# A change to a kernel

A Trainium2 kernel in raw Bass. Each change is traced through the code before it is run; then its result is given, and at the end why.

## The inputs

From the reference program:

~~~python
kernel_name = 'mk_recurrent_d4_jaxref_r8_984bf0'
~~~

The reference program's inputs, by name, type and shape:

~~~text
L0_attn_x: float32 [1, 2048, 128]
L0_attn_Wq: float32 [128, 128]
L0_attn_bq: float32 [128]
L0_attn_Wk: float32 [128, 128]
L0_attn_bk: float32 [128]
L0_attn_Wv: float32 [128, 128]
L0_attn_bv: float32 [128]
L0_attn_Wo: float32 [128, 128]
L0_attn_bo: float32 [128]
L0_ffn_weight: float32 [128, 128]
L0_ffn_aux_weight1: float32 [128, 128]
L0_ffn_aux_weight2: float32 [128, 128]
L0_ffn_bias: float32 [128]
L1_attn_Wq: float32 [128, 128]
L1_attn_bq: float32 [128]
L1_attn_Wk: float32 [128, 128]
L1_attn_bk: float32 [128]
L1_attn_Wv: float32 [128, 128]
L1_attn_bv: float32 [128]
L1_ffn_router_weight: float32 [32, 128]
L1_ffn_e_score_bias: float32 [32]
L1_ffn_gate_up_proj: float32 [32, 128, 128]
L1_ffn_down_proj: float32 [32, 128, 64]
L1_ffn_shared_gate_w: float32 [128, 128]
L1_ffn_shared_up_w: float32 [128, 128]
L1_ffn_shared_down_w: float32 [128, 128]
L2_attn_W_qkv: float32 [384, 128]
L2_attn_b_qkv: float32 [384]
L2_ffn_Wg: float32 [128, 24]
L2_ffn_W1: float32 [24, 128, 512]
L2_ffn_b1: float32 [24, 512]
L2_ffn_W2: float32 [24, 512, 128]
L2_ffn_b2: float32 [24, 128]
L2_ffn_ln_hid_w: float32 [4, 512]
L2_ffn_ln_hid_b: float32 [4, 512]
L2_ffn_ln_out_w: float32 [128]
L2_ffn_ln_out_b: float32 [128]
L3_attn_qw: float32 [128, 128]
L3_attn_kw: float32 [128, 128]
L3_attn_vw: float32 [128, 128]
L3_attn_ow: float32 [128, 128]
L3_ffn_Wr: float32 [128, 8]
L3_ffn_br: float32 [8]
L3_ffn_W1: float32 [8, 128, 512]
L3_ffn_b1: float32 [8, 512]
L3_ffn_W2: float32 [8, 512, 128]
L3_ffn_b2: float32 [8, 128]
~~~

## The kernel

This version passes the check below. Parts that the changes do not touch are left out, as marked.

~~~python
from contextlib import ExitStack
import concourse.bass as bass
import numpy as np
from concourse import mybir
F32, BF16, I32 = mybir.dt.float32, mybir.dt.bfloat16, mybir.dt.int32
ALU, ACT, AX = mybir.AluOpType, mybir.ActivationFunctionType, mybir.AxisListType
T = 2048
D = 128
P = 128
NT = T // P
BLK = 512
NB = T // BLK
TPB = BLK // P
HEADS = 16
HD = D // HEADS
PARTS = 3
PRODUCTS = (3, 3, 1)
STK = sum(PRODUCTS) * HD
HALF = 64
# ... lines 20 to 30 left out
        self.engine, self.sem, self.n = engine, sem, 0
# ... lines 32 to 35 left out
class Stage:
# ... lines 37 to 40 left out
    def __exit__(self, *said):
        done = self.ctx.__exit__(*said)
# ... lines 43 to 45 left out
    def sb(self, name, shape, dt=F32):
        return self.ctx.enter_context(self.nc.sbuf_tensor(f"{self.tag}_{name}", list(shape), dt))
    def ps(self, name, shape, dt=F32):
        return self.ctx.enter_context(self.nc.psum_tensor(f"{self.tag}_{name}", list(shape), dt))
    def sem(self, name):
        sem = self.nc.alloc_semaphore(f"{self.tag}_{name}")
        self.sems.append(sem)
        return sem
# ... lines 54 to 62 left out
def load_constants(nc, K, A):
    with Stage(nc, "load") as S:
# ... lines 65 to 70 left out
        def _(sp):
            for dst, src in first:
                sp.dma_start(dst, src).then_inc(loaded, 16)
            for dst, n in ((K.squares, "squares"), (K.narrow, "narrow")):
                sp.dma_start(dst[:], A[n]).then_inc(K.weights_loaded, 16)
# ... lines 76 to 78 left out
        def _(dve):
# ... lines 80 to 86 left out
            dve.tensor_copy(K.ident_low[:, :], K.ident[HALF:P, :]).then_inc(made, 1)
            dve.tensor_scalar(K.neg_below_low[:, :], masks[HALF:P, 1, :], NEG, None, ALU.mult).then_inc(made, 1)
class Norm:
    def __init__(self, K, S, layer, pT):
        self.K, self.layer, self.pT = K, layer, pT
        self.mv = S.sb("norm_mv", [P, NT, 2])
        self.var, self.rstd, self.tmp = (S.sb(f"norm_{n}", [P, NT]) for n in ("var", "rstd", "tmp"))
        self.order, self.normed, self.turned, self.kept = (
            S.sem(f"norm_{n}") for n in ("order", "normed", "turned", "kept"))
    def act(self, act):
        for c in range(NB):
            act.wait_ge(self.turned, c + 1)
            act.activation(self.K.xnT[:, c * BLK:(c + 1) * BLK], self.pT[:, c % 2, :], ACT.Copy).then_inc(self.kept, 1)
    def dve(self, dve):
        K, mv = self.K, self.mv
# ... lines 102 to 111 left out
        for t in range(NT):
            dve.tensor_scalar(K.xn[:, t, :], K.x[:, t, :], mv[:, t, 0:1], self.rstd[:, t:t + 1],
                              ALU.subtract, ALU.mult).then_inc(self.normed, 1)
    def pe_turn(self, pe, c):
        if c >= 2:
            pe.wait_ge(self.kept, c - 1)
# ... lines 118 to 121 left out
    def pe(self, pe, block):
        for c in range(NB + 1):
            if c < NB:
                self.pe_turn(pe, c)
            if c >= 1:
                pe.wait_ge(self.kept, c)
                block(c - 1)
class Top1Routing:
    def __init__(self, nc, K, S, logits_bank, places_bank):
        E, SH = L3_E, [P, NT, L3_E]
        self.K = K
# ... lines 133 to 139 left out
        self.routed, self.exp_ready, self.exped, self.order, self.picked, self.located, self.counted = (
            S.sem(f"route_{n}") for n in ("routed", "exp_ready", "exped", "order", "picked", "located", "counted"))
# ... lines 142 to 160 left out
    def dve_step(self, dve, i):
        K, E, SH = self.K, L3_E, [P, NT, L3_E]
# ... lines 163 to 182 left out
        if i == 2:
# ... lines 184 to 186 left out
            chain(dve.scalar_tensor_tensor(cand, hit, float(4 * E), iota, ALU.mult, ALU.add))
# ... lines 188 to 190 left out
        if i == 3:
            dve.wait_ge(self.located, 1)
            chain(dve.tensor_copy(self.count[:, :, :], self.counts))
            for e in range(E):
                last = dve.tensor_tensor_scan(self.through[:, :, e], self.count[:, :, e], self.none[:, :], 0.0,
                                              ALU.add, ALU.add)
            chain(last)
        if i == 4:
# ... lines 199 to 203 left out
            chain(dve.tensor_tensor_scan(self.end[:, :], self.tiles_of[:, :], self.none[:, 0:E], 0.0, ALU.add, ALU.add))
            chain(dve.tensor_tensor(self.start[:, :], self.end[:, :], self.tiles_of[:, :], ALU.subtract))
        if i == 5:
            chain(dve.tensor_tensor(base, self.through[:, :, :], self.count[:, :, :], ALU.subtract))
            chain(dve.scalar_tensor_tensor(base, self.start[:, :].unsqueeze(1).broadcast_to(SH), float(P), base,
                                           ALU.mult, ALU.add))
            dve.tensor_tensor(base, base, self.within, ALU.add).then_inc(self.counted, 1)
# ... lines 211 to 216 left out
            SB = [P, L3_TILES, E]
            chain(dve.tensor_tensor(self.behind[:, :, :], K.iota[:, 0:L3_TILES].unsqueeze(2).broadcast_to(SB),
                                    self.end[:, :].unsqueeze(1).broadcast_to(SB), ALU.is_ge))
            chain(dve.reduce_sum(self.expert[:, :], self.behind[:, :, :], AX.X))
            chain(dve.tensor_scalar(self.expert[:, :], self.expert[:, :], float(E - 1), None, ALU.min))
            dve.tensor_copy(K.tile_expert[:, :], self.expert[:, :])
# ... lines 223 to 229 stand in the diff
        pv = S.ps("pv", [P, 2, BLK])
        norm = Norm(K, S, layer, pv)
        swp = S.sb("swp", [P, 2, BLK]) if rope else None
# ... lines 233 to 240 stand in the diff
        ones_in = S.sem("ones_in")
# ... lines 242 to 254 stand in the diff
                sp.dma_start(dst, src).then_inc(sem, 16)
            if rope:
                sp.wait_ge(K.rope_loaded, 32)
            for dst, src, sem in loads:
                sp.dma_start(dst, src).then_inc(sem, 16)
            for w in range(2):
                for a, done in enumerate((hi, mid, lo)):
                    sp.wait_ge(done, NB * (w + 1))
# ... lines 263 to 278 stand in the diff
                w, b = divmod(n, NB)
                cols = slice(b * BLK, (b + 1) * BLK)
                if n == 0:
                    pe.wait_ge(K.weights_loaded, WEIGHT_LOADS)
                    if rope:
                        pe.wait_ge(scaled_q, 2)
                if n >= 4:
                    pe.wait_ge(whole, n - 3)
                mm = pe.matmul(pq[:, n % 4, :], w_qk[w], K.xnT[:, cols], start=True, stop=True)
                if rope:
                    if n >= 2:
                        pe.wait_ge(whole, n - 1)
                    mm = pe.matmul(ps_swap[:, n % 2, :], w_swapped[w], K.xnT[:, cols], start=True, stop=True)
                mm.then_inc(projected, 1)
                if rope and n == PLACES_AT:
                    routing.pe_places(pe)
            early = 2 if rope else NB
            norm.pe(pe, lambda b: project(b) if b < early else None)
            if rope:
                routing.pe_logits(pe)
            for n in range(early, N):
                project(n)
            if rope:
                pe.wait_ge(routing.counted, 1)
            for t in range(NT if rope else 0):
                if t % TPB == 0 and t >= 2 * TPB:
                    pe.wait_ge(vkept, t // TPB - 1)
                mm = pe.matmul(pv[:, t // TPB % 2, t % TPB * P:(t % TPB + 1) * P], K.xnT[:, t * P:(t + 1) * P],
                               wv, start=True, stop=True)
                if t % TPB == TPB - 1:
                    mm.then_inc(vproj, 1)
# ... lines 310 to 312 left out
        def _(act):
            if rope:
                act.wait_ge(K.weights_loaded, WEIGHT_LOADS)
                for i, w in enumerate((wq, rope[0])):
                    act.mul(scaled[:, i, :], w, scale).then_inc(scaled_q, 1)
            norm.act(act)
            if not rope:
                act.wait_ge(K.weights_loaded, WEIGHT_LOADS)
                act.mul(bias[:, :], bq, scale).then_inc(scaled_q, 1)
                act.wait_ge(scaled_q, 1)
            for n in range(N + 1):
                w, b = divmod(n, NB)
# ... lines 325 to 342 stand in the diff
                for c in range(NB):
# ... lines 344 to 355 stand in the diff
                w, b = divmod(n, NB)
                cols = slice(b * BLK, (b + 1) * BLK)
                dve.wait_ge(projected, n + 1)
                chain(dve.tensor_tensor(swp[:, n % 2, :], ps_swap[:, n % 2, :], rope[3][:, cols], ALU.mult))
                if n >= 4:
                    dve.wait_ge(hi, n - 3)
                chain(dve.tensor_tensor(full[:, n % 4, :], pq[:, n % 4, :], rope[2][:, cols], ALU.mult))
                dve.tensor_tensor(full[:, n % 4, :], full[:, n % 4, :], swp[:, n % 2, :], ALU.add).then_inc(whole, 1)
            if rope:
                turn(0)
            for n in range(N + 1):
                if rope and n + 1 < N:
                    turn(n + 1)
                if n < N:
                    w, b = divmod(n, NB)
# ... lines 371 to 384 stand in the diff
                            routing.dve_step(dve, i)
def query_loads(K, h):
    yield 0, 2 * PARTS * HD, K.parts[0][h].rearrange("a d t -> (a d) t").unsqueeze(0).broadcast_to([2, PARTS * HD, T])
    yield 2 * PARTS * HD, STK, K.parts[0][h, 0]
def key_loads(K, h):
    for part, n in enumerate(PRODUCTS):
        at = sum(PRODUCTS[:part]) * HD
        yield at, at + n * HD, K.parts[1][h, part].unsqueeze(0).broadcast_to([n, HD, T])
def first_queries(K, causal):
# ... lines 394 to 404 stand in the diff
    runs = []
    if causal:
        units = [[piece(u, b) for b in range(NB)] for u in range(4)]
        units += [[piece(u + 8, 3, True)] + [piece(u, b) for b in (1, 2, 3)] for u in range(4, 8)]
        units += [[piece(u, 3, True), piece(u, 2, True), piece(u + 1, 2), piece(u + 1, 3)] for u in (8, 10)]
    else:
        units = [[piece(u, b) for b in range(NB)] for u in range(NT)]
    for i in range(NT):
        hi = (i + 1) * P if causal else T
        blocks = [(b, min(BLK, hi - b * BLK)) for b in range(NB) if b * BLK < hi]
        each = 1 if causal else 2
        for k in range(0, len(blocks), each):
            runs.append((i, blocks[k:k + each], causal and k + each >= len(blocks)))
    return units, runs
def attention_heads(nc, K, layer, causal, scatter=None, spread=()):
    units, runs = causal_plan(causal)
    NU, ITEMS = len(units), len(runs)
    chunks = [(u, k) + piece for u, pieces in enumerate(units) for k, piece in enumerate(pieces)]
    NC = len(chunks)
    first_chunk = [NB * u for u in range(NU + 2)]
    ROUND = 3
    SLACK = 2
    LEAD = SLACK + (ITEMS * 2 // 5 if causal else ITEMS // 4)
    EVEN = 550
    FILLED, RING, SUMS = (3, 3, 2) if causal else (4, 3, 1)
    before = [sum(len(blocks) for _, blocks, _ in runs[:j]) for j in range(ITEMS + 1)]
    BLOCKS = before[-1]
    load = [EVEN + sum(c1 - c0 for _, _, c0, c1, _ in pieces) for pieces in units]
    upto = [round(ITEMS * sum(load[:u]) / sum(load)) for u in range(NU + 1)]
# ... lines 434 to 438 left out
    with Stage(nc, f"heads{layer}") as S:
        qs = [K.first_q] + [S.sb(f"qs{i}", [P, T], BF16) for i in range(1, ROUND)]
        ks = [K.first_k] + [S.sb(f"ks{i}", [P, T], BF16) for i in range(1, ROUND)]
# ... lines 442 to 446 left out
        left, warm = S.sb("left", [P, NT]), S.sb("warm", [P, 1])
        if causal:
# ... lines 449 to 454 left out
        preset, scored, exped, filled, taken, splitting, split, rows_in, v_in, used, ot_kept, zeroed = (
            S.sem(n) for n in ("preset", "scored", "exped", "filled", "taken", "splitting", "split", "rows_in", "v_in",
                               "used", "ot_kept", "zeroed"))
        v_preset, masked_set = S.sem("v_preset"), S.sem("masked_set")
        feed = None if causal else FirstFeedForward(K, S, pS, probs)
        divide = None if causal else Denominators(K, S, ot[(HEADS - 1) % ROUND][:, 0, :])
        ones_set = [None] + [S.sem(f"ones_set{i}") for i in range(1, ROUND)]
        stacked = [K.first_loaded[causal]] + [S.sem(f"stacked{i}") for i in range(1, ROUND)]
# ... lines 463 to 469 stand in the diff
            for h in range(HEADS):
                one_head(h // ROUND, h % ROUND)
        def exists(p, c):
            return not isinstance(p, int) or ROUND * p + c < HEADS
        def place(p, c, n):
            return n + (1 if n >= TURN_AT and exists(p, c + 1) else 0)
        def load_stacks(p, c):
            h = ROUND * p + c
            for half in (0, HALF):
                for row, end, src in query_loads(K, h):
                    yield qs[c % ROUND][half + row:half + end, :], src, stacked[c % ROUND]
                for row, end, src in key_loads(K, h):
                    yield ks[c % ROUND][half + row:half + end, :], src, stacked[c % ROUND]
        def split_max(queue, g):
            queue.wait_ge(splitting, 4 * g + 1)
            if g > 0:
                queue.wait_ge(rows_in, 16 * PARTS * g)
            queue.tensor_copy(max_parts[:, 0, :], neg_max[:, :]).then_inc(splitting, 1)
            queue.wait_ge(splitting, 4 * g + 2)
            queue.tensor_tensor(left[:, :], neg_max[:, :], max_parts[:, 0, :], ALU.subtract).then_inc(splitting, 1)
            queue.wait_ge(splitting, 4 * g + 3)
            queue.tensor_copy(max_parts[:, 1, :], left[:, :]).then_inc(splitting, 1)
            queue.wait_ge(splitting, 4 * g + 4)
            queue.tensor_tensor(max_parts[:, 2, :], left[:, :], max_parts[:, 1, :], ALU.subtract).then_inc(split, 1)
        def store_sums(queue, h, c, stored):
            for b in range(NB):
                queue.dma_start(K.head_out[h, :, b * BLK:(b + 1) * BLK], ot[c][b * 32:b * 32 + HD + 1, 0, :])\
                     .then_inc(stored, 16)
            for k, b in SECOND:
                queue.dma_start(K.head_more[h, :, (b - 2) * BLK:(b - 1) * BLK], ot[c][k * 32:k * 32 + HD + 1, 1, :])\
                     .then_inc(stored, 16)
        LAST = HEADS - 1
        def store_last(queue, turn):
            queue.wait_ge(ot_kept, LAST + 2)
            kept = ot[LAST % ROUND]
# ... lines 505 to 507 left out
            for dst, src in pieces[turn::2]:
                queue.dma_start(dst, src).then_inc(last_stored, 16)
        @block.sync
        def _(sp):
# ... lines 512 to 515 left out
            def one_head(p, c):
                if exists(p, c + 2):
                    for i, (dst, src, sem) in enumerate(load_stacks(p, c + 2)):
                        sp.wait_ge(scored, EVENTS * (ROUND * p + c) + 2 + 2 * i)
                        sp.dma_start(dst, src).then_inc(sem, 16)
# ... lines 521 to 525 left out
                for dst, src, sem in spread[ROUND * p + c:ROUND * p + c + 1]:
                    sp.dma_start(dst, src).then_inc(sem, 16)
            sp.wait_ge(ones_set[1], 1)
            for dst, src, sem in load_stacks(0, 1):
                sp.dma_start(dst, src).then_inc(sem, 16)
# ... lines 531 to 544 left out
        def _(pool):
            def take_v(p, c):
# ... lines 547 to 549 left out
                pool.tensor_copy(vh[c % ROUND][:, :, 0:HD], K.v[:, :, bass.ds(h * HD, HD)]).then_inc(v_in, 1)
            def one_head(p, c):
# ... lines 552 to 559 left out
                if not causal and exists(p, c + 1):
# ... lines 561 to 571 left out
            for i in range(1, ROUND):
                pool.memset(ks[i][HALF // 2:HALF, :], 1.0).then_inc(ones_set[i], 1)
                pool.wait_ge(ones_set[i], 1)
            for i in range(ROUND):
                pool.memset(vh[i][:, :, HD:VW], 0.0).then_inc(zeroed, 1)
            pool.wait_ge(zeroed, ROUND)
            for i in range(ROUND):
                pool.memset(vh[i][:, :, HD:HD + 1], 1.0).then_inc(v_preset, 1)
# ... lines 580 to 583 left out
            if not causal:
# ... lines 585 to 587 left out
        def _(pe):
            def bank_of(c, j, k):
                return (BLOCKS * c + before[j] + k) % FILLED
            def fill(p, c, j):
                n = BLOCKS * (ROUND * p + c) + before[j + 1]
                i, blocks, _ = runs[j]
# ... lines 594 to 599 stand in the diff
                    rows = slice(HALF, HALF + STK)
                    mm = pe.matmul(pM[:, bank_of(c, j, k), 0:w], qs[c % ROUND][rows, i * P:(i + 1) * P],
                                   ks[c % ROUND][rows, b * BLK:b * BLK + w], start=True, stop=True)
                mm.then_inc(filled, 1)
            def turn(p, c, event):
                e, slot = event
# ... lines 606 to 610 left out
            def score_chunk(p, c, n):
# ... lines 612 to 619 left out
                diag = causal and c0 == u * P
                rows, mask = slice(0, STK + PARTS), slice(0, HALF)
# ... lines 622 to 679 left out
        def _(act):
# ... lines 681 to 685 left out
            def keep_sums(h):
                act.wait_ge(used, NU * (h + 1) + 2)
                act.activation(ot[h % ROUND][:, 0, :], pO[:, 0, :], ACT.Copy).then_inc(ot_kept, 1)
# ... lines 689 to 712 left out
        def _(dve):
            def take(p, c, j):
# ... lines 715 to 717 left out
                at = [(BLOCKS * c + before[j] + k) % FILLED for k in range(len(blocks))]
                if not causal:
                    both = pM[:, at[0]:at[0] + 2, :]
                    dve.reduce_max(run_max[:, i, blocks[0][0] // 2:blocks[0][0] // 2 + 1], both.rearrange("p k c -> p (k c)"),
                                   AX.X).then_inc(taken, 2)
                else:
                    for (b, w), bank in zip(blocks, at):
                        if masked:
                            if BLOCKS * g + before[j] > TPB:
                                dve.wait_ge(taken, BLOCKS * g + before[j] - TPB + 1)
                            dve.tensor_tensor_reduce(masked_out[:, i % TPB, 0:w], pM[:, bank, 0:w], mask_end[:, BLK - w:BLK], 1.0,
                                                     LOWEST, ALU.add, ALU.max, run_max[:, i, b:b + 1]).then_inc(taken, 1)
                            continue
                        dve.reduce_max(run_max[:, i, b:b + 1], pM[:, bank, 0:w], AX.X).then_inc(taken, 1)
                if j < ITEMS - 1:
                    return
                dve.wait_ge(taken, BLOCKS * (g + 1))
# ... lines 735 to 769 left out
class FirstFeedForward:
    STEPS = 4 * NB
    def __init__(self, K, S, ring, probs):
        self.K, self.ring, self.probs = K, ring, probs
        self.ffn, self.ffn_kept, self.tanhed, self.gate_kept, self.bias_gated = (
            S.sem(n) for n in ("ffn", "ffn_kept", "tanhed", "gate_kept", "bias_gated"))
    def pe_step(self, pe, m):
        K, ring = self.K, self.ring.shape[1]
# ... lines 778 to 782 left out
        cols = slice(b * BLK, (b + 1) * BLK)
# ... lines 784 to 786 left out
        else:
            still, w, bias = ((self.probs[1], K.w["L0_ffn_aux_weight2"], K.row["L0_ffn_bias"]),
# ... lines 789 to 795 left out
    def act_all(self, act):
        K, ring = self.K, self.ring.shape[1]
        for m in range(self.STEPS):
            n, b = divmod(m, NB)
            cols = slice(b * BLK, (b + 1) * BLK)
            act.wait_ge(self.ffn, m + 1)
            if n < 2:
                act.activation(self.probs[n][:, cols], self.ring[:, m % ring, :], ACT.Copy).then_inc(self.ffn_kept, 1)
# ... lines 804 to 815 left out
    def pool_gate_bias(self, pool):
        K = self.K
# ... lines 818 to 821 left out
        pool.tensor_tensor(K.x[:, :, :], K.x[:, :, :], K.xn[:, :, :], ALU.add).then_inc(self.bias_gated, 1)
    def pe_done(self, pe):
        pe.wait_ge(self.ffn_kept, self.STEPS)
class Denominators:
    def __init__(self, K, S, last):
        self.K, self.last = K, last
# ... lines 828 to 832 left out
    def sp_others(self, sp):
        K, n, rows = self.K, self.others, slice(0, self.others * HD)
        sp.dma_start(self.packed[rows, :], K.head_out[0:n, HD, :].rearrange("h (c t) -> h c t", c=HD))\
          .then_inc(self.den_in, 16)
        sp.dma_start(K.sums0[rows, :], K.head_out[0:n, 0:HD, :]).then_inc(self.rows_in, 16)
# ... lines 838 to 841 left out
        sp.dma_start(K.inv0[rows, :], K.head_inv[0:n].unsqueeze(1).broadcast_to([n, HD, T])).then_inc(self.rows_in, 16)
    def sp_last(self, sp):
        K, rows = self.K, slice(self.others * HD, P)
# ... lines 845 to 849 left out
    def spread_inverse(self, queue, turn):
        K, rows = self.K, slice(self.others * HD, P)
        queue.wait_ge(self.last_inverted, 1)
# ... lines 853 to 863 left out
def finish_layer0(nc, K):
    with Stage(nc, "finish0") as S:
        sums, inv = K.sums0, K.inv0
        pR = S.ps("pR", [P, NB, BLK])
        scaled, rows, order = (S.sem(n) for n in ("scaled", "rows", "order"))
# ... lines 869 to 880 left out
        def _(dve):
            chain = Chain(dve, order)
            for c in range(NB):
                cols = slice(c * BLK, (c + 1) * BLK)
                dve.wait_ge(K.last_in[c], 32)
                dve.tensor_tensor(sums[:, cols], sums[:, cols], inv[:, cols], ALU.mult).then_inc(scaled, 1)
# ... lines 887 to 896 left out
class Top6Routing:
    def __init__(self, nc, K, A, S):
        E = L1_E
        self.K, self.A = K, A
# ... lines 901 to 906 left out
        (self.routed, self.exp_ready, self.exped, self.order, self.weighed, self.turned, self.comb_kept) = (
            S.sem(f"route_{n}") for n in (
                "routed", "exp_ready", "exped", "order", "weighed", "turned", "comb_kept"))
    def store(self, sp):
        for c in range(2):
            cols = slice(c * T // 2, (c + 1) * T // 2)
            sp.wait_ge(self.comb_kept, c + 1)
            sp.dma_start(self.K.comb1[:, cols], self.combT[:, cols]).then_inc(self.K.comb_stored, 16)
# ... lines 915 to 928 left out
    def dve_keep(self, dve, banks):
        for c in range(2):
            dve.wait_ge(self.turned, c + 1)
            cols = slice(c * T // 2, (c + 1) * T // 2)
            dve.tensor_copy(self.combT[:, cols], banks[0:L1_E, cols]).then_inc(self.comb_kept, 1)
    def dve_step(self, dve, i, bank):
        K, E = self.K, L1_E
        shape = [P, NT, E]
        gates, total, mask, hit = self.gates[:, :, :], self.total[:, :], self.mask[:, :, :], self.hit[:, :, :]
        if i == 0:
# ... lines 939 to 943 left out
            dve.tensor_tensor(self.shifted[:, :, :], logits, self.mx[:, :].unsqueeze(2).broadcast_to(shape),
                              ALU.subtract).then_inc(self.exp_ready, 1)
# ... lines 946 to 976 left out
def attention_row_sums(nc, K, A, layer, wq, wk, wv, bq, bk, bv, loads=()):
    scale = float(np.float32(1.0) / np.sqrt(np.float32(D)))
    with Stage(nc, f"rowsum{layer}") as S:
# ... lines 980 to 985 left out
        (projected, kept, vproj, vkept, scored, maxed, exped, order) = (
            S.sem(n) for n in ("projected", "kept", "vproj", "vkept", "scored", "maxed", "exped", "order"))
# ... lines 988 to 996 left out
        def _(pe):
# ... lines 998 to 1013 left out
            for i in range(NT):
# ... lines 1015 to 1018 left out
                hi = (i + 1) * P
# ... lines 1020 to 1031 left out
        def _(act):
            norm.act(act)
            for n in range(2 * NB):
                w, b = divmod(n, NB)
                act.wait_ge(projected, n + 1)
                act.activation((qT, kT)[w][:, b * BLK:(b + 1) * BLK], pS[w][:, b * BLK:(b + 1) * BLK], ACT.Identity,
                               bias=(bq, bk)[w][:, :]).then_inc(kept, 1)
            for i in range(NT):
                if i == 1:
                    routing.act_exp(act)
                hi = (i + 1) * P
# ... lines 1043 to 1080 left out
def ffn_top6(nc, K):
    with Stage(nc, "top6") as S:
# ... lines 1083 to 1087 left out
        order, opened, gated, mixed, downed, y_kept, y_turned, g_kept, mixing, summing = (S.sem(n) for n in (
# ... lines 1089 to 1215 left out
class Attention2:
    def __init__(self, K, S, banks):
        self.K = K
        self.w_qk, self.b_qk = (K.w["L2_Wq"], K.w["L2_Wk"]), (K.col["L2_bq"], K.col["L2_bk"])
        self.wv, self.bv = K.w["L2_Wv"], K.row["L2_bv"]
        self.scale = float(np.float32(1.0) / np.sqrt(np.float32(D)))
# ... lines 1222 to 1230 left out
            S.sem(n) for n in ("projected", "kept", "vproj", "vkept", "scored", "maxed", "exped", "turned",
                               "turn_kept", "summed", "inverted", "finished", "att_order"))
        self.groups = [i // TPB + 1 for i in ATT_ORDER]
        self.before = [sum(self.groups[:s]) for s in range(NT + 1)]
# ... lines 1235 to 1248 left out
    def act_project(self, act):
        for n in range(2 * NB):
            w, b = divmod(n, NB)
            act.wait_ge(self.projected, n + 1)
            act.activation((self.qT, self.kT)[w][:, b * BLK:(b + 1) * BLK], self.pS[:, b, :], ACT.Identity,
                           bias=self.b_qk[w]).then_inc(self.kept, 1)
# ... lines 1255 to 1261 left out
        K = self.K
# ... lines 1263 to 1314 left out
    def act_exp(self, act, s):
        i = ATT_ORDER[s]
        act.wait_ge(self.maxed, s + 1)
        act.activation(self.probs[s % 2][:, 0:(i + 1) * P], self.scores_row[:, 0:(i + 1) * P], ACT.Exp,
                       bias=self.neg[:, i:i + 1], scale=self.scale, accum_out=self.den[:, i:i + 1])\
# ... lines 1320 to 1341 left out
def layer2(nc, K, A):
    E, H, R, SH = L2_E, L2_H, L2_HALF, [P, NT, L2_E]
    GT = NT // L2_GROUPS
    HALF_TILES = NT // 2
    with Stage(nc, "second") as S:
# ... lines 1347 to 1351 left out
        def part(n):
            return work[:, n * NT * E:(n + 1) * NT * E].rearrange("p (t e) -> p t e", e=E)
        raw, shifted, gates, hit, cand, prod, base = (part(n) for n in range(7))
        chosen, kept = [part(7), part(8)], [part(9), part(10)]
# ... lines 1356 to 1371 left out
        bias, bias_more, sel = S.sb("bias", [R, H + D], BF16), S.sb("bias_more", [R, H + D], BF16), S.sb(
# ... lines 1373 to 1400 left out
        def few_at(j):
            at = j % 2 * L2_AT_ONCE
            return few[:, at:at + L2_AT_ONCE, :]
        X_AT = [0, 1, 2, 3, 4, 5, 6, 7, 4, 5, 6, 7]
        def x_rows_at(j):
            at, rows = X_AT[j], slice(X_AT[j] % 4 * L2_AT_ONCE, (X_AT[j] % 4 + 1) * L2_AT_ONCE)
# ... lines 1407 to 1471 left out
        def _(pe):
# ... lines 1473 to 1504 left out
            def open_tile(n):
                e = n % E
                j, at = divmod(n, L2_AT_ONCE)
# ... lines 1508 to 1520 left out
            for n in range(L2_TILES):
                open_tile(n)
                j, at = divmod(n, L2_AT_ONCE)
# ... lines 1524 to 1563 left out
        def _(act):
# ... lines 1565 to 1576 left out
            for n in range(L2_TILES):
# ... lines 1578 to 1581 left out
                j, at = divmod(n, L2_AT_ONCE)
# ... lines 1583 to 1596 left out
            def keep_y(n):
                j, at = divmod(n, L2_AT_ONCE)
# ... lines 1599 to 1623 left out
        def _(dve):
# ... lines 1625 to 1716 left out
            def combine_out(c):
# ... lines 1718 to 1734 left out
                for t in rows:
                    dve.scalar_tensor_tensor(K.g[:, t, :], y_got[0][:, t, :], rstd[:, t:t + 1], ln_out[:, 1, :],
                                             ALU.mult, ALU.add).then_inc(out_normed, 1)
# ... lines 1738 to 1767 left out
        def _(pool):
# ... lines 1769 to 1776 left out
            def gather(c):
                for t in range(TPB * c, TPB * (c + 1)):
                    if t >= TPB:
                        pool.wait_ge(taken, t - TPB + 1)
# ... lines 1781 to 1830 left out
class Top1Scatter:
    def __init__(self, nc, K):
        self.K, self.scattered = K, nc.alloc_semaphore("scattered3")
        self.listed = nc.alloc_semaphore("listed3")
    def tile(self, pool, t):
        K = self.K
# ... lines 1837 to 1853 left out
        K = self.K
# ... lines 1855 to 1858 left out
def experts_top1(nc, K, out):
    RING, rows, rows_in = L3_RING, K.rows3, K.rows3_in
    with Stage(nc, "experts3") as S:
# ... lines 1862 to 1868 left out
        turned, turn_kept, w1_kept, opened_a, opened_b, rectified_a, rectified_b, closed, kept = (
            S.sem(n) for n in ("turned", "turn_kept", "w1_kept", "opened_a", "opened_b", "rectified_a", "rectified_b",
                               "closed", "kept"))
        sums_in, den_in, inverted, inv_stored, inv_in, scaled, projected, s_kept, order = (
            S.sem(n) for n in ("sums_in", "den_in", "inverted", "inv_stored", "inv_in", "scaled", "projected", "s_kept",
# ... lines 1874 to 1881 left out
        LAST = L3_TILES - 1
        SCALE_AT = 12
# ... lines 1884 to 1898 left out
        def _(pool):
# ... lines 1900 to 1905 left out
            pool.dma_start(sums[:, :], K.head_out[:, 0:HD, :]).then_inc(sums_in, 16)
            pool.dma_start(sums_more[:, :], K.head_more[:, 0:HD, :]).then_inc(sums_in, 16)
            pool.wait_ge(inverted, 1)
            for half in range(2):
                pool.dma_start(K.head_inv[:, half * T // 2:(half + 1) * T // 2].rearrange("h (c t) -> h c t", c=HD // 2),
                               packed[half * P // 2:(half + 1) * P // 2, :]).then_inc(inv_stored, 16)
            pool.wait_ge(inv_stored, 32)
            pool.dma_start(den[:, :], K.head_inv.unsqueeze(1).broadcast_to([HEADS, HD, T])).then_inc(inv_in, 16)
            for k in range(L3_TILES):
                pool.wait_ge(kept, k + 1)
# ... lines 1916 to 1921 left out
        def _(pe):
# ... lines 1923 to 1927 left out
            def open_tile(k):
# ... lines 1929 to 1931 left out
                for f in range(L3_F):
                    bank, done, free = (pA, opened_a, rectified_a) if f < 2 else (pB, opened_b, rectified_b)
# ... lines 1934 to 1937 left out
                    if f % 2 == 1:
                        mm.then_inc(done, 1)
            def close_tile(k):
                e, n = expert(pe, k), k % 2
                if k >= 2:
                    pe.wait_ge(kept, k - 1)
# ... lines 1944 to 1963 left out
            for b in range(NB):
# ... lines 1965 to 1968 left out
                mm.then_inc(projected, 1)
        @block.scalar
        def _(act):
            def keep_turned(k):
# ... lines 1973 to 1975 left out
                act.activation(rowsT[:, k % 2, :], pT[:, k % 2, 0:P], ACT.Copy).then_inc(turn_kept, 1)
            def rectify(k):
# ... lines 1978 to 1981 left out
                for f in range(2):
                    last = act.activation(innerT[:, n, f * P:(f + 1) * P], pA[:, n, f * P:(f + 1) * P], ACT.Relu,
                                          bias=w1[:, n, L3_H + f:L3_H + f + 1])
# ... lines 1985 to 1994 left out
            for b in range(NB):
                act.wait_ge(projected, b + 1)
# ... lines 1997 to 2004 left out
        def _(dve):
# ... lines 2006 to 2024 left out
            def keep_result(k):
                e = expert(dve, k)
                dve.wait_ge(closed, k + 1)
                dve.tensor_tensor(outs[:, k, :], pY[:, k % 2, 0:D], K.b2_3[:, bass.ds(e, 1), :], ALU.add)\
                   .then_inc(kept, 1)
# ... lines 2030 to 2036 left out
            for k in range(L3_TILES):
# ... lines 2038 to 2043 left out
                if SCALE_AT <= k < SCALE_AT + NB:
                    cols = slice((k - SCALE_AT) * BLK, (k - SCALE_AT + 1) * BLK)
# ... lines 2046 to 2050 left out
                    dve.tensor_tensor(sums[:, cols], sums[:, cols], den[:, cols], ALU.mult).then_inc(scaled, 1)
            for c in range(NB):
# ... lines 2053 to 2056 left out
                dve.tensor_tensor(K.x[:, ts, :], K.x[:, ts, :], gate[:, ts, :], ALU.add).then_inc(summed, 1)
# ... lines 2058 to 2064 left out
def recurrent_layers(nc, A, out):
    with ExitStack() as ctx:
        def sb(name, shape, dt=F32):
            return ctx.enter_context(nc.sbuf_tensor(f"k_{name}", list(shape), dt))
        def dram(name, shape, dt=F32):
            return nc.dram_tensor(f"k_{name}_dram", tuple(shape), dt, kind="Internal").ap()
        K = Kept()
        K.x, K.xn, K.s, K.g, K.v = (sb(n, [P, NT, D]) for n in ("x", "xn", "s", "g", "v"))
        K.xnT = sb("xnT", [D, T])
        K.ident = sb("ident", [P, P])
        K.ident_b, K.above_b, K.ones_b, K.neg_above, K.neg_below = (
            sb(n, [P, P], BF16) for n in ("ident_b", "above_b", "ones_b", "neg_above", "neg_below"))
        K.ident_low, K.neg_below_low = (sb(n, [HALF, P], BF16) for n in ("ident_low", "neg_below_low"))
        K.squares = sb("squares", [D, len(SQUARES), D])
        K.w = {n: K.squares[:, i, :] for i, n in enumerate(SQUARES)}
        K.narrow = sb("narrow", [P, sum(NARROW.values())])
        K.col, at = {}, 0
# ... lines 2082 to 2084 left out
        K.iota, K.floor, K.after = K.col["c_iota"], K.col["c_floor"], K.col["c_after"]
        K.wr1, K.wg2, K.wr3 = K.col["wr1"], K.col["wg2"], K.col["wr3"]
        K.sgate1, K.sup1, K.sdown1 = K.w["sgate1"], K.w["sup1"], K.w["sdown1"]
        K.rows_of = sb("rows_of", [P, sum(ROWS.values())])
        K.row, at = {}, 0
# ... lines 2090 to 2092 left out
        K.stats = sb("stats", [P, NT, 6])
        K.coef = sb("coef", [P, 2, NT])
        K.slot_i, K.place_i = sb("slot_i", [P, 2, NT], I32), sb("place_i", [P, 2, NT], I32)
        K.parts = [dram(f"parts{w}", (HEADS, PARTS, HD, T), BF16) for w in range(2)]
        K.head_out = dram("head_out", (HEADS, HD + 1, T))
        slots_x, slots_hid = ([dram(f"{n}{k}", ((L2_SLOTS + T) * w,)) for k in range(2)]
                              for n, w in (("x_slots", D), ("hid_slots", L2_H)))
        K.x_slots, K.hid_slots = ([a.rearrange("(n d) -> n d", d=w) for a in slots]
                                  for slots, w in ((slots_x, D), (slots_hid, L2_H)))
        K.h_slots, K.y_slots = ([dram(f"{n}{k}", (L2_SLOTS, w)) for k in range(2)]
                                for n, w in (("h_slots", L2_H), ("y_slots", D)))
        slots_x3 = dram("x3_slots", (L3_TILES * P * D,))
        K.x3_slots, K.y_tokens = slots_x3.rearrange("(n d) -> n d", d=D), dram("y_tokens", (T + L3_TILES * P, D))
        K.token_of, K.token_ids = dram("token_of", (L3_TILES * P, 1), I32), sb("token_ids", [P, NT], I32)
        K.rows3_in = [nc.alloc_semaphore(f"rows3_in{n}") for n in range(L3_GROUPS)]
        K.slot_token = sb("slot_token", [P, L3_TILES], I32)
        K.head_more = dram("head_more", (HEADS, HD + 1, T // 2))
        K.head_inv = dram("head_inv", (HEADS, T))
        K.last_in = [nc.alloc_semaphore(f"last_in{b}") for b in range(NB)]
        K.sums0, K.inv0 = K.xnT, K.s[:, :, :].rearrange("p t d -> p (t d)")
        K.to_clear = [a[0:n * w].rearrange("(p c) -> p c", p=P) for a, n, w in (
            *((a, L2_SLOTS, D) for a in slots_x), *((a, L2_SLOTS, L2_H) for a in slots_hid),
            (slots_x3, L3_TILES * P, D))]
        K.slot3_i, K.gate = sb("slot3_i", [P, NT], I32), sb("gate", [P, NT])
        K.tile_expert = sb("tile_expert", [P, L3_TILES], I32)
        K.weights_loaded, K.l1_loaded, K.rope_loaded, K.l3_loaded, K.cleared = (
            nc.alloc_semaphore(n) for n in ("weights_loaded", "l1_loaded", "rope_loaded", "l3_loaded", "cleared"))
        K.clears = 16 * (2 + sum(-(-a.shape[1] // CLEAR) for a in K.to_clear))
        with ExitStack() as layer1:
            def sb1(name, shape, dt=F32):
                return layer1.enter_context(nc.sbuf_tensor(f"k_{name}", list(shape), dt))
            K.zeros = sb1("zeros", [P, CLEAR])
            K.comb1, K.comb_stored = dram("comb1", (L1_E, T)), nc.alloc_semaphore("comb_stored")
            K.row_den, K.row_zero, K.row_inv, K.row_weight = (
                sb1(n, [P, NT]) for n in ("row_den", "row_zero", "row_inv", "row_weight"))
# ... lines 2128 to 2134 stand in the diff
            clears = [(a[:, c:min(c + CLEAR, a.shape[1])], K.zeros[:, 0:min(CLEAR, a.shape[1] - c)], K.cleared)
                      for a in K.to_clear for c in range(0, a.shape[1], CLEAR)]
            clears += [(K.token_of, A["c_spare3"], K.cleared), (K.token_ids[:, :], A["c_ids"], K.cleared)]
            attention_heads(nc, K, 0, causal=False, spread=clears)
            first0.close()
            finish_layer0(nc, K)
            loads = [(dst[:], A[n], K.l1_loaded) for dst, n in ((K.gate1, "gate1"), (K.up1, "up1"), (K.down1, "down1"))]
# ... lines 2142 to 2145 left out
        K.w1_3, K.w2_3 = sb("w1_3", [D, L3_E, L3_H + L3_F]), sb("w2_3", [P, L3_E, L3_F, D])
        K.b2_3, K.rows3 = sb("b2_3", [P, L3_E, D]), sb("rows3", [P, L3_TILES, D])
        with ExitStack() as first3:
            K.first_q, K.first_k = (first3.enter_context(nc.sbuf_tensor(f"heads3_{n}_first", [P, T], BF16)) for n in "qk")
            with ExitStack() as rotary:
                K.cos, K.sin = (rotary.enter_context(nc.sbuf_tensor(f"k_{n}", [D, T], F32)) for n in ("cos", "sin"))
                head_projections(nc, K, 3, K.w["L3_attn_qw"], K.w["L3_attn_kw"], K.w["L3_attn_vw"],
                                 rope=(K.w["L3_qw_swapped"], K.w["L3_kw_swapped"], K.cos, K.sin),
                                 first=[(K.cos[:], A["c_cos"], K.rope_loaded), (K.sin[:], A["c_sin"], K.rope_loaded)],
                                 loads=[(dst[:], src, K.l3_loaded) for dst, src in (
                                     (K.w1_3, A["w1_3"]), (K.w2_3, A["w2_3"]),
                                     (K.b2_3, A["L3_ffn_b2"].partition_broadcast(P)))])
            attention_heads(nc, K, 3, causal=True, scatter=Top1Scatter(nc, K))
        experts_top1(nc, K, out)
def constants():
    i, tok = np.arange(P), np.arange(NT)[None, :] * P + np.arange(P)[:, None]
    masks = np.stack([i[None, :] > i[:, None], i[None, :] < i[:, None], np.ones((P, P), bool)], axis=1)
# ... lines 2163 to 2168 left out
    freq = np.arange(T, dtype=f32)[None, :] * (f32(1) / f32(10000) ** (np.arange(0, HD, 2, dtype=f32) / f32(HD)))[:, None]
# ... lines 2170 to 2219 left out
~~~

## The check

Each version is built for the chip and then run in the instruction-level simulator with its race detector on. The run must end, and the outputs must be finite and agree with the reference within bounds. A version can fail by a data race, a semaphore race, a deadlock, NaN or inf, wrong values, a read of memory that it has not written, or a refusal by the build. The simulator fills memory that was never written with NaN and refuses most reads of bytes that still belong to an earlier tile. The race detector takes semaphore waits and drains, with what follows from them, as order. Queue order serves between TensorE's matmuls and transposes, except in the row-tile case below; on another engine it does not order a compute instruction's write after an earlier compute instruction's read, whatever the distance. It also counts as data races, when nothing orders them, two engines on one PSUM bank and 32-partition quadrant, reads included; two matmuls from different row tiles of one tiling mode into one bank and quadrant; and two Pool instructions in which different Q7 cores both read or both write the same 16 partitions, the cores being counted from each operand's start partition. A wait on an engine's compute instruction covers its earlier compute instructions. Most reads of SBUF or PSUM bytes last written under another tensor's name are refused, padding included.

## Change 1, to the kernel above

~~~diff
--- before.py
+++ after.py
@@ -223,7 +223,7 @@
 def head_projections(nc, K, layer, wq, wk, wv=None, bq=None, bk=None, rope=None, first=(), loads=()):
     with Stage(nc, f"proj{layer}") as S:
         scale = float(np.float32(HD) ** np.float32(-0.5))
-        full = S.sb("full", [P, 4, BLK])
+        full = S.sb("full", [P, 4, BLK]) if rope else None
         rest = S.sb("rest", [P, 4, BLK])
         parts = [[S.sb(f"part{w}{a}", [P, T], BF16) for a in range(PARTS)] for w in range(2)]
         pq = S.ps("pq", [P, 4, BLK])
@@ -233,8 +233,8 @@
         ps_swap = S.ps("ps_swap", [P, 2, BLK]) if rope else None
         scaled = S.sb("scaled", [P, 2, D]) if rope else None
         bias = None if rope else S.sb("bias", [P, 1])
-        (projected, vproj, taken, vkept, scaled_q, order, whole, hi, r1, mid, lo) = (
-            S.sem(n) for n in ("projected", "vproj", "taken", "vkept", "scaled_q", "order", "whole", "hi", "r1", "mid",
+        (projected, vproj, vkept, scaled_q, order, whole, hi, r1, mid, lo) = (
+            S.sem(n) for n in ("projected", "vproj", "vkept", "scaled_q", "order", "whole", "hi", "r1", "mid",
                                "lo"))
         stored = [S.sem(f"stored_{n}") for n in "qk"]
         routing = Top1Routing(nc, K, S, pv[:, 0, :], pv[:, 1, :]) if rope else None
@@ -242,13 +242,16 @@
         ROUTE_AT, PLACES_AT = (0, 1, 2, 5, 6, 6, 7, 8), 5
         block = S.block()
         N = 2 * NB
-        whole = whole if rope else taken
+        whole = whole if rope else r1
         w_qk = (scaled[:, 0, :] if rope else wq, wk)
         w_swapped = (scaled[:, 1, :], rope[1]) if rope else None
-        def load_first_queries(queue):
+        def load_first_queries(queue, landed):
             queue.wait_ge(stored[0], 16 * PARTS)
             for dst, src in first_queries(K, bool(rope)):
-                queue.dma_start(dst, src).then_inc(K.first_loaded[bool(rope)], 16)
+                queue.dma_start(dst, src).then_inc(landed[bool(rope)], 16)
+        def load_first_keys(queue, landed, part, half):
+            for dst, src in first_keys(K, parts[1][part], part, half):
+                queue.dma_start(dst, src).then_inc(landed[bool(rope)], 16)
         @block.sync
         def _(sp):
             for dst, src, sem in first:
@@ -263,16 +266,21 @@
                     if w == 1:
                         if a == 0:
                             sp.wait_ge(ones_in, 1)
-                        for dst, src in first_keys(K, parts[1][a], a):
-                            sp.dma_start(dst, src).then_inc(K.first_loaded[bool(rope)], 16)
-                    sp.dma_start(K.parts[w][:, a, :, :], parts[w][a][:, :]).then_inc(stored[w], 16)
-                    if rope and (w, a) == (1, 0):
-                        load_first_queries(sp)
+                        load_first_keys(sp, K.first_loaded, a, 0)
+                    if w == 0 or rope:
+                        sp.dma_start(K.parts[w][:, a, :, :], parts[w][a][:, :]).then_inc(stored[w], 16)
             for w in range(2):
                 sp.wait_ge(stored[w], 16 * PARTS)
+            sp.wait_ge(K.first_loaded[bool(rope)], 16 * (sum(PRODUCTS) + (0 if rope else 4)))
         @block.gpsimd
         def _(pool):
             pool.memset(K.first_k[HALF // 2:HALF, :], 1.0).then_inc(ones_in, 1)
+            for a, done in enumerate((hi, mid, lo)):
+                pool.wait_ge(done, 2 * NB)
+                load_first_keys(pool, K.first_by_pool, a, HALF)
+                if rope and a == 0:
+                    load_first_queries(pool, K.first_by_pool)
+            pool.wait_ge(K.first_by_pool[bool(rope)], 16 * (sum(PRODUCTS) + (4 if rope else 0)))
         @block.tensor
         def _(pe):
             def project(n):
@@ -325,18 +333,19 @@
                 cols = slice(b * BLK, (b + 1) * BLK)
                 if n < N and not rope:
                     act.wait_ge(projected, n + 1)
-                    if n >= 4:
-                        act.wait_ge(r1, n - 3)
-                    act.activation(full[:, n % 4, :], pq[:, n % 4, :], ACT.Identity, bias=(bias[:, :], bk)[w],
-                                   scale=scale if w == 0 else 1.0).then_inc(taken, 1)
-                if n < N:
+                    act.activation(parts[w][0][:, cols], pq[:, n % 4, :], ACT.Identity, bias=(bias[:, :], bk)[w],
+                                   scale=(scale, 1.0)[w]).then_inc(hi, 1)
+                elif n < N:
                     act.wait_ge(whole, n + 1)
                     act.activation(parts[w][0][:, cols], full[:, n % 4, :], ACT.Copy).then_inc(hi, 1)
                 if n >= 1:
                     w, b = divmod(n - 1, NB)
                     act.wait_ge(r1, n)
-                    act.activation(parts[w][1][:, b * BLK:(b + 1) * BLK], rest[:, (n - 1) % 4, :], ACT.Copy)\
-                       .then_inc(mid, 1)
+                    part, left = parts[w][1][:, b * BLK:(b + 1) * BLK], rest[:, (n - 1) % 4, :]
+                    if rope:
+                        act.activation(part, left, ACT.Copy).then_inc(mid, 1)
+                    else:
+                        act.activation(part, left, ACT.Identity, bias=(bias[:, :], bk)[w]).then_inc(mid, 1)
                 if rope and n == ROUTE_AT[1]:
                     routing.act_exp(act)
             if rope:
@@ -344,12 +353,17 @@
                     act.wait_ge(vproj, c + 1)
                     act.activation(*v_block(c), ACT.Copy).then_inc(vkept, 1)
             else:
-                load_first_queries(act)
+                for a, done in enumerate((hi, mid, lo)):
+                    act.wait_ge(done, 2 * NB)
+                    act.dma_start(K.parts[1][:, a, :, :], parts[1][a][:, :]).then_inc(stored[1], 16)
+                load_first_queries(act, K.first_loaded)
         @block.vector
         def _(dve):
             chain = Chain(dve, order)
             norm.dve(dve)
             dve.wait_ge(K.weights_loaded, WEIGHT_LOADS)
+            if not rope:
+                dve.wait_ge(scaled_q, 1)
             if rope:
                 dve.wait_ge(K.rope_loaded, 32)
             def turn(n):
@@ -371,14 +385,22 @@
                     dve.wait_ge(hi, n + 1)
                     if n >= 4:
                         dve.wait_ge(lo, n - 3)
-                    dve.tensor_tensor(rest[:, n % 4, :], full[:, n % 4, :], parts[w][0][:, b * BLK:(b + 1) * BLK],
-                                      ALU.subtract).then_inc(r1, 1)
+                    part = parts[w][0][:, b * BLK:(b + 1) * BLK]
+                    if rope:
+                        dve.tensor_tensor(rest[:, n % 4, :], full[:, n % 4, :], part, ALU.subtract).then_inc(r1, 1)
+                    else:
+                        dve.scalar_tensor_tensor(rest[:, n % 4, :], pq[:, n % 4, :], (scale, 1.0)[w], part, ALU.mult,
+                                                 ALU.subtract).then_inc(r1, 1)
                 if n >= 1:
                     w, b = divmod(n - 1, NB)
                     cols = slice(b * BLK, (b + 1) * BLK)
                     dve.wait_ge(mid, n)
-                    dve.tensor_tensor(parts[w][2][:, cols], rest[:, (n - 1) % 4, :], parts[w][1][:, cols],
-                                      ALU.subtract).then_inc(lo, 1)
+                    if rope:
+                        dve.tensor_tensor(parts[w][2][:, cols], rest[:, (n - 1) % 4, :], parts[w][1][:, cols],
+                                          ALU.subtract).then_inc(lo, 1)
+                    else:
+                        dve.scalar_tensor_tensor(parts[w][2][:, cols], rest[:, (n - 1) % 4, :], (bias[:, :], bk)[w],
+                                                 parts[w][1][:, cols], ALU.add, ALU.subtract).then_inc(lo, 1)
                 if rope:
                     for i, at in enumerate(ROUTE_AT):
                         if at == n:
@@ -394,11 +416,10 @@
     for half in (0, HALF):
         for row, end, src in query_loads(K, 0):
             yield K.first_q[half + row:half + end, :], src
-def first_keys(K, kept, part):
+def first_keys(K, kept, part, half):
     n, at = PRODUCTS[part], sum(PRODUCTS[:part]) * HD
-    for half in (0, HALF):
-        for k in range(n):
-            yield K.first_k[half + at + k * HD:half + at + (k + 1) * HD, :], kept[0:HD, :]
+    for k in range(n):
+        yield K.first_k[half + at + k * HD:half + at + (k + 1) * HD, :], kept[0:HD, :]
 def causal_plan(causal):
     def piece(u, b, second=False):
         return u, b, max(b * BLK, u * P if causal else 0), (b + 1) * BLK, second
@@ -463,7 +484,8 @@
         ot_stored = [S.sem(f"ot_stored{i}") for i in range(ROUND)]
         last_stored = S.sem("last_stored")
         block = S.block()
-        LOADS, FIRST_LOADS = 10, 4 + 2 * sum(PRODUCTS)
+        LOADS, FIRST_KEYS, FIRST_QUERIES = 10, sum(PRODUCTS), 4
+        FIRST_LOADS = FIRST_KEYS + (0 if causal else FIRST_QUERIES)
         SECOND = sorted({(k, b) for _, k, _, b, _, _, second in chunks if second})
         STORES = NB + len(SECOND)
         def every_head(one_head):
@@ -594,6 +616,8 @@
                 if j == 0:
                     loads = LOADS * (p + c // ROUND + 1) + (FIRST_LOADS - LOADS if c % ROUND == 0 else 0)
                     pe.wait_ge(stacked[c % ROUND], 16 * loads)
+                    if (p, c) == (0, 0):
+                        pe.wait_ge(K.first_by_pool[causal], 16 * (FIRST_KEYS + (FIRST_QUERIES if causal else 0)))
                 if not isinstance(n, int) or n > FILLED:
                     pe.wait_ge(taken, n - FILLED)
                 for k, (b, w) in enumerate(blocks):
@@ -2128,7 +2152,8 @@
             K.gate1, K.up1, K.down1 = sb1("gate1", [D, L1_E * L1_I]), sb1("up1", [D, L1_E * L1_I]), sb1(
                 "down1", [P, L1_J, D])
             first0 = layer1.enter_context(ExitStack())
-            K.first_loaded = [nc.alloc_semaphore(f"first_loaded{i}") for i in range(2)]
+            K.first_loaded, K.first_by_pool = ([nc.alloc_semaphore(f"{n}{i}") for i in range(2)]
+                                               for n in ("first_loaded", "first_by_pool"))
             K.first_q, K.first_k = (first0.enter_context(nc.sbuf_tensor(f"heads0_{n}_first", [P, T], BF16)) for n in "qk")
             load_constants(nc, K, A)
             head_projections(nc, K, 0, K.w["L0_attn_Wq"], K.w["L0_attn_Wk"], bq=K.col["L0_attn_bq"], bk=K.col["L0_attn_bk"])
~~~

### Trace

1. Hunks in order.
- `full` exists only with rope. Semaphore `taken` is removed, and without rope `whole` aliases `r1`.
- `load_first_queries` takes a semaphore list; `load_first_keys` is new.
- sp: loads keys for half 0 only, stores `K.parts[1]` only with rope, drops its query load, and gains a final wait on `first_loaded`.
- pool: loads keys for half HALF, plus the queries with rope, on the new `first_by_pool`.
- act without rope: writes `parts[w][0]` straight from `pq`, adds the bias on `mid`, issues the `K.parts[1]` stores and the queries.
- dve without rope: waits `scaled_q`, reads `pq` for `rest`, adds the bias in `lo`.
- `first_keys` takes one half. `FIRST_LOADS` is recounted, pe gains a wait on `first_by_pool`, and the semaphores are allocated.

2. Arithmetic without rope. Let s be the scale, p the value in `pq`, b the bias. Then hi = bf16(s·p + b), `rest` = s·p − hi, mid = bf16(rest + b), lo = (rest + b) − mid. The sum hi + mid + lo is s·p + b as before. `rest` is near −b in size, so its fp32 rounding is about 2^-24·|b|, negligible. For w=0 `bias` already holds `bq·scale`; for w=1 scale is 1.0 and the bias is `bk`. The values agree.

3. PSUM `pq`, shape [P, 4, 512] fp32, one bank per slot. The Trainium skill, page "PSUM — Partial Sum Buffer", states that two engines on one bank and quadrant collide, reads included. Does act's read of slot n%4 overlap dve's new read? dve runs `dve.wait_ge(hi, n + 1)` first, and `hi` reaches n+1 on completion of act's read. pe refills at n≥4 after `pe.wait_ge(whole, n - 3)`, now `r1`: at n=4, r1≥1 means dve read slot 0, after act did; at n=7, r1≥4 frees slot 3. act's next read of the slot follows `projected` n+1. All three engines are chained per bank.

4. `rest` ring. dve writes slot n%4 after `dve.wait_ge(lo, n - 3)`; lo n−3 followed `mid` n−3, so act's read is covered too. The removed `act.wait_ge(r1, n - 3)` guarded only `full`, and `parts` columns are written once. With rope, the `elif` branch is the old code.

5. Cycle check without rope. act trip n: needs projected n+1, gives hi n+1, needs r1 n, gives mid n. dve trip n: needs hi n+1, gives r1 n+1, needs mid n, gives lo n. pe project 4 needs r1 1. With early = NB, projects 0 to 3 run inside `norm.pe` without that wait. r1 1 needs hi 1, which needs projected 1 and `norm.act`, whose `turned` counts pe gives earlier. At n=8 act needs r1 8, given in dve trip 7; hi, mid, lo each end at 8.

6. `bias` read by dve. act writes it with `act.mul(...).then_inc(scaled_q, 1)` after `norm.act`; dve waits `scaled_q` 1 after `norm.dve`, which `norm.act` depends on, so no cycle forms. One increment exists without rope. `bk` is covered by `weights_loaded`. Legality: the first `scalar_tensor_tensor` has one PSUM tensor input, an immediate and an SBUF bf16 tile. The second has SBUF inputs and an fp32 [P,1] pointer, all from partition 0, matching the start-partition rule.

7. Counts without rope. `stored[0]`: three sp stores, 48. `stored[1]`: three act stores, 48, awaited in full by sp. act waits hi, mid, lo at 8 before each store, its own engine's semaphores included. `first_loaded[0]`: 7 key DMAs from sp plus 2×2 query DMAs from act = 11, so 176, equal to 16·(7+4). `first_by_pool[0]`: 7 DMAs, 112. Every wait is on the full total, so no partial count can satisfy it.

8. Counts with rope. `first_loaded[1]`: 7 DMAs, 112. `first_by_pool[1]`: 3 keys, 4 queries, 3 keys, 1 key = 11, so 176. pool's query load waits `stored[0]` 48, which sp issues after lo 4, independent of pool. The old total 18 splits as 7+11 either way.

9. Attention waits. `FIRST_LOADS` is 11 non-causal and 7 causal. At (p,c)=(0,0): 10 + (11−10) = 11, or 10 + (7−10) = 7. Head 3, reached as (0,3): 20+1 = 21 = 11+10, causal 17 = 7+10. `load_stacks` yields 2×(2+3) = 10 per head. The `first_by_pool` wait is 112 or 176, matching steps 7 and 8. `(p, c) == (0, 0)`: `every_head` prints `one_head(h // ROUND, h % ROUND)` over a Python range, so p is an int there. The rest of that function is partly left out. Both DMA sets also land before the projection stage's sp and pool programs end.

10. `first_k` writes. The memset covers rows 32 to 64. sp's half 0 writes rows 0 to 56, overlapping 32 to 56, after `sp.wait_ge(ones_in, 1)`. Do pool's DMAs overlap the memset without a wait? They write rows 64+at: 64 to 88, 88 to 112, 112 to 120, all at or above 64. The ranges are disjoint, so pool needs no wait on `ones_in`. Sources `parts[1][a][0:8]` are read by sp, pool and act DMAs after the same `done` at 8; these are reads only. The same rows of `first_q` and `first_k` end up written as before.

11. Pool neighbours. The check counts two Pool instructions, when nothing orders them, in which different Q7 cores both read or both write the same 16 partitions. The Trainium skill, page "DMA: Bandwidth & Descriptors", states that a GpSimd DMA has its descriptors written by Q7 cores while the SDMA engines move the data. The destinations in `first_k` are pairwise disjoint rows and the single memset covers other rows. The passing kernel's `pool.dma_start(den[:, :], ...broadcast_to(...))` has the same broadcast form as the queries; dtypes are bf16 to bf16, with 4 KiB contiguous rows, so a few dozen descriptors per DMA.

12. One semaphore, several queues. `first_loaded[0]` takes sp and act, both hardware-generated queues. `first_by_pool` is raised by pool alone and starts at 0 for each index. `stored[1]` has one issuer per mode. Both `first_by_pool` entries are allocated at kernel level and persist to layer 3; net semaphore growth is one or two.

13. Stage end. The sources in `parts` are freed with the stage. sp waits `stored[0]`, `stored[1]` and `first_loaded`; pool waits `first_by_pool`. Every DMA that reads `parts` is awaited inside the stage, and later reads of `K.parts[1]` follow `stored[1]`. SBUF use falls in layer 0.

14. Weighing. Counts agree in both modes, no wait cycle was found, and the values match. The riskiest new access is dve's read of `pq` between act's read and pe's refill, closed by `dve.wait_ge(hi, n + 1)` and `pe.wait_ge(whole, n - 3)` on `r1`. A smaller risk lies in the new Pool DMAs into `first_k`, closed by disjoint rows. The version is expected to pass.

Verdict before the run: it passes the check (chance of passing: 77 in 100).

### Result

The version passed the check. It also gave the right result on a Trainium2 chip.

## Why change 1 passed

A near version failed with a data race:

~~~text
RaceCondition: Single-core race (core 0)
WRITE(heads0_probs0) without proper synchronization with prior op READ(proj0_part12) that updates first_loaded0 to 128, but this WRITE only waited on first_loaded0 >= 0. The prior op is SDMA packets on HWDGE queue of SP (qSPDynamicHW) engines 0,1,2,3,4,5,6,7 (#15 on engine 0).
Prior Instruction I-115 :  SP DMACopy wait:S[proj0_lo]>=8 out=[dt.bfloat16@heads0_k_first_set+98304:[[2048, 8], [1, 2048]]] in=[dt.bfloat16@proj0_part12_set:[[2048, 8], [1, 2048]]] queue=qSPDynamicHW mode=Copy oob_is_err=True cce_op=AluOpType.bypass single_packet=False ant_dge_precooked=False  update:S[first_loaded0]+=16
[cut]
~~~

From that version to this one:

~~~diff
--- before.py
+++ after.py
@@ -272,4 +272,5 @@
             for w in range(2):
                 sp.wait_ge(stored[w], 16 * PARTS)
+            sp.wait_ge(K.first_loaded[bool(rope)], 16 * (sum(PRODUCTS) + (0 if rope else 4)))
         @block.gpsimd
         def _(pool):
@@ -280,4 +281,5 @@
                 if rope and a == 0:
                     load_first_queries(pool, K.first_by_pool)
+            pool.wait_ge(K.first_by_pool[bool(rope)], 16 * (sum(PRODUCTS) + (4 if rope else 0)))
         @block.tensor
         def _(pe):
~~~

The change could most easily have broken at the end of the `head_projections` stage. `parts` is allocated with `S.sb` and freed with the stage, and the next stage reuses those bytes. `load_first_keys` reads `parts[1][a]` by DMA and signals only `first_loaded` or `first_by_pool`. Two final waits cover those reads: sp's `sp.wait_ge(K.first_loaded[bool(rope)], ...)` at 176 without rope and 112 with, and pool's `pool.wait_ge(K.first_by_pool[bool(rope)], ...)` at 112 and 176.

The near version lacks both. Its message names I-115, an SP copy from `proj0_part12` into `heads0_k_first`, against a write of `heads0_probs0` that "only waited on first_loaded0 >= 0". That is the part-2, half-0 key load, and sp's new wait covers it. pool's wait does the same for its own copies; its removal alone was not run.

The rule is in the message, and the Trainium skill, page "DMA: Bandwidth & Descriptors", agrees: only a DMA's full semaphore count shows completion, and completion is not FIFO per issuing engine. Without rope, waiting on `stored[1]`, which act's stores now raise, therefore does not cover sp's or pool's key loads. The original kernel had no such wait either; there sp issued the `K.parts[1]` store behind the key loads and awaited `stored[1]`, which likely covered them for the checker. Without rope, the change moves that store to act.

The trace in hindsight. Step 13 decided it: every DMA that reads `parts` is awaited before the stage frees it. The counts of steps 7 to 9 recount correctly (176, 112, 48; 11, 7, 21, 17). Step 14 ranked dve's read of `pq` as the riskiest access and omitted the stage end, where the near version failed. Step 13 rested on the left-out lines of `Stage.__exit__`, step 5 on those of `norm.dve` and `pe_turn`, and step 11 partly on a form used elsewhere in the passing kernel. The pass settles step 11's doubt for the checker: the Pool DMAs into `first_k` were not flagged.

To carry over. When a change moves DMAs that read stage-local SBUF to another queue or semaphore, check that each such DMA is still shown complete, for instance by a wait on its own semaphore at its full count, before the freed bytes are written again. A wait on another DMA's semaphore, or a consumer's wait in the next stage, need not order that stage's other writes to the reused bytes.
